# A change to a kernel

A Trainium2 kernel in raw Bass. Each change is traced through the code before it is run; then its result is given, and at the end why.

## The kernel

This version passes the check below. Parts that the changes do not touch are left out, as marked.

~~~python
from contextlib import ExitStack
import concourse.bass as bass
from concourse import mybir
F32 = mybir.dt.float32
I32 = mybir.dt.int32
U8 = mybir.dt.uint8
ALU = mybir.AluOpType
ACT = mybir.ActivationFunctionType
P = 128
FIELDS = 32
QUADS = P // FIELDS
BATCH = 512
DIM = 256
CHUNKS = DIM // P
GROUPS = BATCH // QUADS
SLOTS = FIELDS // QUADS
H1 = 512
H2 = 256
N1 = H1 // P
N2 = H2 // P
DENSE = 16
ROW_BYTES = DIM * 4
BLOCK = 128
BLOCKS = BATCH // BLOCK
BLOCK_GROUPS = BLOCK // QUADS
HOTS = (0, 4, 4, 2)
HOT = max(HOTS)
HOT_CHUNKS = 8
HOT_BATCH = BATCH - BLOCK
UNIT = tuple((l, b) for b in range(BLOCKS - 1) for l in range(HOT - HOTS[b + 1], HOT))
UNITS = len(UNIT)
UNIT_STEPS = HOT_CHUNKS * CHUNKS
MASKS = 3
COLD = tuple(FIELDS - hot for hot in HOTS)
OWN = tuple(QUADS * cold for cold in COLD)
BLOCK_FETCHES = tuple(BLOCK_GROUPS - hot for hot in HOTS)
FIRST_FETCH = tuple(sum(BLOCK_FETCHES[:b]) for b in range(BLOCKS))
FETCHES = sum(BLOCK_FETCHES)
PAIRS = FETCHES // 2
RING = 24
PARTS = tuple((BLOCK_GROUPS * b + first, BLOCK_GROUPS * b + end) for b in range(BLOCKS)
# ... lines 42 to 44 left out
SET = 32
SETS = BLOCK // SET
FIRST_SET = len(PARTS) - SETS
HALF = FIELDS // 2
FOURS = HALF // QUADS
PACKED = FOURS + 1
ALONE = ((3, 15, 0), (2, 11, 60))
MOVED = ((1, 7, 20, 0), (0, 3, 24, 1))
DENSE_ALONE = 104
MOVES = len(ALONE) + len(MOVED)
SINGLE = (43, 83, 109)
SP_ROWS = 320
ACT_ROWS = P * len(SINGLE) - SP_ROWS
ACT_ROW_PAIRS = range(10, 42)
LOAD = 32
GATHERED = tuple(n for n in range(FETCHES) if n not in SINGLE)
FIRST_IDLE_PASSES = (26, 36)
SET_AT = {52: 0, 55: 1}
SUM_AT = {56: 0}
def block_of(fetch):
    return max(b for b in range(BLOCKS) if fetch >= FIRST_FETCH[b])
def group_of(fetch):
    b = block_of(fetch)
    return BLOCK_GROUPS * b + fetch - FIRST_FETCH[b]
def groups_by(pair):
    fetch = 2 * pair + 2
    return group_of(fetch) if fetch < FETCHES else GROUPS
def last_pair(b):
    return (FIRST_FETCH[b] + BLOCK_FETCHES[b]) // 2 - 1
# ... lines 74 to 88 left out
DOTS_AT = dots_by_pair()
MOVE_AT = {**{20 + n: ((0, n),) for n in range(MOVES)}, **{34 + n: ((1, n),) for n in range(MOVES)},
# ... lines 91 to 111 left out
MLP_AT = mlp_stages()
def lookups_by_pair():
    at = {}
    pair = 1
    for unit in range(UNITS):
        first = 0
# ... lines 118 to 122 left out
LOOKUP_AT = lookups_by_pair()
UNIT_END = {unit: pair for pair, (unit, _, end) in LOOKUP_AT.items() if end == UNIT_STEPS}
FIRST_USE = {l: min(n for n, (table, _) in enumerate(UNIT) if table == l) for l, _ in UNIT}
UNIT_START = {unit: pair for pair, (unit, first, _) in LOOKUP_AT.items() if first == 0}
LOAD_AT = {1: ("table", 1, 0), 2: ("table", 1, 1), 4: ("table", 2, 0), 5: ("table", 2, 1), 6: ("ids", 1),
           7: ("table", 3, 0), 8: ("table", 3, 1), 9: ("ids", 2),
           **{10 + n: ("w1_packed", n) for n in range(PACKED)}, 16: ("w2",),
           **{24 + n: ("w1", n) for n in range(SLOTS)}}
def tower_kernel(nc, ids, single_ids, hot_ids, hot_tables, tables, dense, w1, w1_packed, w2, vectors, y):
    with ExitStack() as ctx:
        def sb(name, shape, dt=F32):
            return ctx.enter_context(nc.sbuf_tensor(name, shape, dt))
        def psum(name, shape):
            return ctx.enter_context(nc.psum_tensor(name, shape, F32))
        def sem(name):
            return ctx.enter_context(nc.semaphore(name))
        ids_sb = sb("ids_sb", [P, 2, FETCHES], I32)
        idx = sb("idx", [P, FETCHES], I32)
        ident = sb("ident", [P, P])
# ... lines 142 to 155 left out
        w1_sb = sb("w1_sb", [P, SLOTS, H1])
        w1_packed_sb = sb("w1_packed_sb", [P, PACKED, H1])
        w2_sb = sb("w2_sb", [P, N1, H2])
        vec_sb = sb("vec_sb", [P, N1 + 2 * N2])
        h1 = sb("h1", [P, N1, BLOCK])
        sums = sb("sums", [P, SETS, H1])
        adder = sb("adder", [P, SET])
        h2 = sb("h2", [P, N2, BLOCK])
        y_row = sb("y_row", [1, BATCH])
        single_u8 = single_rows[:].bitcast(U8)
        tables_u8 = tables.rearrange("r d -> (r d)").bitcast(U8)
        b1 = vec_sb[:, 0:N1]
        b2 = vec_sb[:, N1:N1 + N2]
        w3 = vec_sb[:, N1 + N2:N1 + 2 * N2]
        xt_ps = psum("xt_ps", [P, 2, CHUNKS, 2, P])
        gram_ps = psum("gram_ps", [P, 3, 16, FIELDS])
        hot_ps = psum("hot_ps", [P, 4, BLOCK])
        act_ps = psum("act_ps", [P, 4, BLOCK])
        dve_ps = psum("dve_ps", [P, 4, BLOCK])
        h1_ps = [act_ps[:, 0, :], dve_ps[:, 0, :], act_ps[:, 1, :], dve_ps[:, 1, :]]
        h2_ps = [act_ps[:, 2, :], dve_ps[:, 2, :]]
        y_ps = dve_ps[0:1, 3, :]
        hot_bank = hot_ps[:].rearrange("p a b -> p (a b)")
        last_ps = [xt_ps[:, PAIRS % 2, 0, 0, :], hot_ps[:, 0, :]]
        last_shared_ps = [xt_ps[:, PAIRS % 2, 0:1, 0:1, OWN[-1]:P], hot_ps[:, 0:1, OWN[-1]:P].unsqueeze(1)]
        last_banks = [gram_ps[:, n].rearrange("p a b -> p (a b)")[:, 0:H1 // 2]
                      for n in ((len(PARTS) - 2) % 3, (len(PARTS) - 3) % 3)]
        ids_loaded = sem("ids_loaded")
        single_loaded = sem("single_loaded")
        hot_ids_loaded = [sem(f"hot_ids_loaded_{n}") for n in range(BLOCKS - 1)]
        hot_loaded = [[sem(f"hot_loaded_{l}_{n}") for n in range(2)] for l in range(HOT)]
# ... lines 187 to 189 left out
        z_zeroed = sem("z_zeroed")
# ... lines 191 to 203 left out
        hot_copied = sem("hot_copied")
# ... lines 205 to 211 left out
        hot_placed_last = sem("hot_placed_last")
        gram_done = sem("gram_done")
        adder_ready = sem("adder_ready")
        set_done = sem("set_done")
        set_copied = sem("set_copied")
        last_set_done = sem("last_set_done")
        last_set_act = sem("last_set_act")
        last_set_dve = sem("last_set_dve")
        z_dve = sem("z_dve")
        z_act = sem("z_act")
        h1_done = sem("h1_done")
        h1_act = sem("h1_act")
        h1_dve = sem("h1_dve")
        h2_done = sem("h2_done")
        h2_act = sem("h2_act")
        h2_dve = sem("h2_dve")
        y_done = sem("y_done")
        y_copied = sem("y_copied")
        y_stored = sem("y_stored")
        z_by_quad = z[:].rearrange("p s (g q) -> p q g s", q=QUADS)
        def copy_dots(copy, quads, part, piece):
            first, end = PARTS[part]
            for q, jq in [(q, jq) for q in quads for jq in range(QUADS)][piece[0]:piece[1]]:
# ... lines 235 to 246 left out
        def copy_own(copy, pair, places):
            bank = pair % 2
            if block_of(2 * pair) == 0:
                return copy(xt[:, bank, :, places].rearrange("p k l q f -> p (k l q f)"),
                            xt_ps[:, bank, :, places].rearrange("p k l r -> p (k l r)"))
            b = block_of(2 * pair)
            return copy(xt[:, bank, :, places].rearrange("p k l q f -> p (k l) q f")[:, :, :, 0:COLD[b]],
                        xt_ps[:, bank, :, places, 0:OWN[b]].rearrange("p k l (q f) -> p (k l) q f", q=QUADS))
        def copy_shared(copy, fetch, ps, chunks, count):
            b = block_of(fetch)
            field = fetch - FIRST_FETCH[b]
            to = last_xt[:, b - 1, chunks, 0:HOTS[b]].rearrange("p k g q f -> p k (g q) f")
            return copy(to[:, :, :, field:field + count].rearrange("p k s f -> p k f s"), ps)
        def place_hot(copy, pair):
            s = QUADS * group_of(2 * pair) - BLOCK
            b = block_of(2 * pair)
            return copy(xt[:, pair % 2].rearrange("p k l q f -> p k (l q) f")[:, :, :, COLD[b]:FIELDS],
                        hot_xt[:, :, s:s + 2 * QUADS, HOT - HOTS[b]:HOT])
        def place_hot_last(copy, b):
            s = BLOCK * b - QUADS * HOTS[b]
            return copy(last_xt[:, b - 1, :, 0:HOTS[b]].rearrange("p k g q f -> p k (g q) f")[:, :, :, COLD[b]:FIELDS],
                        hot_xt[:, :, s:s + QUADS * HOTS[b], HOT - HOTS[b]:HOT])
        def fetch_rows(engine, kind, lo, hi):
            _, starts = nc.values_load_multi_w_load_instructions(
                row_at[:, lo:hi], engines=[kind], min_val=0, max_val=(tables.shape[0] - 1) * ROW_BYTES,
                skip_runtime_bounds_check_because="each DMA checks its own address against the table's end")
            for n, start in enumerate(starts):
                at, p = divmod(lo + n, P)
                yield engine.dma_start(single_u8[p:p + 1, at, :], tables_u8[bass.ds(start, ROW_BYTES)]
                                       ).then_inc(single_landed[at], 16)
        block = ctx.enter_context(nc.Block())
        @block.sync
        def _(sp):
            sp.dma_start(ids_sb[:], ids).then_inc(ids_loaded, 16)
            sp.dma_start(single_sb[:], single_ids).then_inc(single_loaded, 16)
            sp.wait_ge(row_at_ready, 1)
            for lo in range(0, SP_ROWS, LOAD):
                for _ in fetch_rows(sp, mybir.EngineType.SP, lo, min(lo + LOAD, SP_ROWS)):
                    pass
            sp.wait_ge(y_copied, BLOCKS)
            sp.dma_start(y.rearrange("b o -> o b"), y_row[:]).then_inc(y_stored, 16)
            sp.wait_ge(y_stored, 16)
        @block.gpsimd
        def _(pool):
            nc.gpsimd.iota(hot_number_i[:], pattern=[[1, HOT_CHUNKS]], base=0,
                           channel_multiplier=HOT_CHUNKS).then_inc(numbered, 1)
            nc.gpsimd.memset(ident[:], 0.0).then_inc(ident_zeroed, 1)
            pool.wait_ge(ident_zeroed, 1)
            nc.gpsimd.affine_select(out=ident[:], in_=ident[:], compare_op=ALU.not_equal, fill=1.0,
                                    base=0, pattern=[[-1, P]], channel_multiplier=1).then_inc(ident_ready, 1)
            pool.wait_ge(idx_ready, 1)
            for n, fetch in enumerate(GATHERED):
                if n == RING:
                    pool.wait_ge(idx_ready, 2)
                if n >= RING:
                    pool.wait_ge(transposed, GATHERED[n - RING] + 1)
                pool.indirect_dma_start(rows[:, n % RING, :], None, tables,
                                        bass.IndirectOffsetOnAxis(idx[:, fetch:fetch + 1], 0)
                                        ).then_inc(rows_landed[n % RING], 16)
        @block.tensor
        def _(pe):
            def fetched(fetch):
                if fetch in SINGLE:
                    n = SINGLE.index(fetch)
                    pe.wait_ge(single_landed[n], 16 * P)
                    return single_rows[:, n, :]
                n = GATHERED.index(fetch)
                pe.wait_ge(rows_landed[n % RING], 16 * (n // RING + 1))
                return rows[:, n % RING, :]
            def transpose_fetch(fetch):
                x = fetched(fetch)
                for k in range(CHUNKS):
                    last = nc.tensor.transpose(xt_ps[:, fetch // 2 % 2, k, fetch % 2, :], x[:, P * k:P * (k + 1)],
                                               ident[:])
                last.then_inc(transposed, 1)
# ... lines 322 to 333 left out
            def gram_fetch(fetch):
                gram_group(group_of(fetch), xt[:, fetch // 2 % 2, :, fetch % 2])
            def gram_last(b):
                pe.wait_ge(hot_placed_last, b)
                for n in range(HOTS[b]):
                    gram_group(BLOCK_GROUPS * (b + 1) - HOTS[b] + n, last_xt[:, b - 1, :, n])
            def wait_placed(pair):
                if block_of(2 * pair) > 0:
                    pe.wait_ge(hot_placed, pair - last_pair(0))
            def gram_pair(pair):
                pe.wait_ge(xt_ready, pair + 1)
                wait_placed(pair)
                for place in range(2):
                    gram_fetch(2 * pair + place)
                b = block_of(2 * pair)
                if b and pair == last_pair(b):
                    gram_last(b)
            def look_up(unit, first, end):
                l, b = UNIT[unit]
                for step in range(first, end):
                    k, c = divmod(step, HOT_CHUNKS)
                    if step == 0:
                        pe.wait_ge(mask_ready, unit + 1)
                        if unit:
                            pe.wait_ge(hot_copied, unit)
                    if unit == FIRST_USE[l] and k == 0 and c % (HOT_CHUNKS // 2) == 0:
                        pe.wait_ge(hot_loaded[l][2 * c // HOT_CHUNKS], 16)
                    last = nc.tensor.matmul(hot_ps[:, k, :], hot_sb[:, l, c, P * k:P * (k + 1)],
                                            mask[:, unit % MASKS, c, :],
                                            start=(c == 0), stop=(c == HOT_CHUNKS - 1))
                if end == UNIT_STEPS:
                    last.then_inc(looked_up, 1)
            def idle(passes):
                for _ in range(passes):
                    nc.tensor.transpose(hot_ps[:, 0, :], ident[:], ident[:])
            def h1_part(b, m, n, count):
                if n == 0:
                    if m == 0 and b:
                        pe.wait_ge(h2_act, b)
                    elif m == 1 and b:
                        pe.wait_ge(y_copied, b)
                    elif m >= 2:
                        pe.wait_ge(h1_dve if m % 2 else h1_act, 2 * b + 1)
                if n == 0 and m == 0:
                    parts = sum(end <= BLOCK_GROUPS * (b + 1) for _, end in PARTS)
# ... lines 379 to 389 left out
                                            start=(s == 0), stop=(s == PACKED - 1))
                if n == count - 1:
                    last.then_inc(h1_done, 1)
            def multiply_set(n, ps, features):
                if n == 0:
                    pe.wait_ge(dense_loaded, 16)
                    pe.wait_ge(w1_loaded, 16 * SLOTS)
                pe.wait_ge(z_dve, FIRST_SET + n + 1)
                pe.wait_ge(z_act, FIRST_SET + n + 1)
                first = BLOCK * (BLOCKS - 1) + SET * n
                for s in range(SLOTS):
                    q = s % QUADS
                    last = nc.tensor.matmul(ps[SET * q:SET * (q + 1), :], z[:, s, first:first + SET],
                                            w1_sb[:, s, features], start=(s < QUADS), stop=(s >= QUADS))
                return last
            def first_sets(n):
                if n:
                    pe.wait_ge(set_copied, n)
                multiply_set(n, hot_bank, slice(0, H1)).then_inc(set_done, 1)
            def add_set(n, m):
                return nc.tensor.matmul(h1_ps[m][:, SET * n:SET * (n + 1)], sums[:, n, P * m:P * (m + 1)], adder[:])
            def add_first_set(n):
                pe.wait_ge(h2_act, BLOCKS - 1)
                pe.wait_ge(y_copied, BLOCKS - 1)
                pe.wait_ge(adder_ready, 1)
                pe.wait_ge(set_copied, n + 1)
                for m in range(N1):
                    add_set(n, m)
            def h2_part(b, m):
                if b == 0:
                    pe.wait_ge(w2_loaded, 16)
                pe.wait_ge(h1_act, 2 * b + 2)
                for k in (0, 2, 1, 3):
                    if m == 0 and k % 2:
                        pe.wait_ge(h1_dve, 2 * b + k // 2 + 1)
                    last = nc.tensor.matmul(h2_ps[m], w2_sb[:, k, P * m:P * (m + 1)],
                                            h1[:, k, :], start=(k == 0), stop=(k == N1 - 1))
                last.then_inc(h2_done, 1)
            def y_all(b):
                if b == 0:
                    pe.wait_ge(vec_loaded, 16)
                pe.wait_ge(h2_dve, b + 1)
                for m in reversed(range(N2)):
                    if m == 0:
                        pe.wait_ge(h2_act, b + 1)
                    last = nc.tensor.matmul(y_ps, w3[:, m:m + 1], h2[:, m, :],
                                            start=(m == N2 - 1), stop=(m == 0))
                last.then_inc(y_done, 1)
            def mlp_at(pair):
                for kind, *what in MLP_AT.get(pair, ()):
                    if kind == "h1":
                        h1_part(*what)
                    elif kind == "h2":
                        h2_part(*what)
                    else:
                        y_all(*what)
# ... lines 446 to 450 left out
            for pair in range(1, PAIRS - 1):
# ... lines 452 to 454 left out
                if pair in LOOKUP_AT:
                    look_up(*LOOKUP_AT[pair])
                mlp_at(pair)
                if pair in SET_AT:
                    first_sets(SET_AT[pair])
                if pair in SUM_AT:
                    add_first_set(SUM_AT[pair])
            gram_pair(PAIRS - 2)
            transpose_fetch(FETCHES - 2)
            x = fetched(FETCHES - 1)
            pe.wait_ge(set_copied, 2)
            for k in range(CHUNKS):
                last = nc.tensor.transpose(last_ps[k], x[:, P * k:P * (k + 1)], ident[:])
            last.then_inc(transposed, 1)
            add_first_set(1)
            pe.wait_ge(xt_ready, PAIRS)
            wait_placed(PAIRS - 1)
            gram_fetch(FETCHES - 2)
            pe.wait_ge(xt_last_dve, 1)
            pe.wait_ge(xt_last_act, 1)
            gram_fetch(FETCHES - 1)
            gram_last(BLOCKS - 1)
            first_sets(SETS - 2)
            for n, ps in enumerate(last_banks):
                multiply_set(SETS - 1, ps, slice(H1 // 2 * n, H1 // 2 * (n + 1))).then_inc(last_set_done, 1)
            add_first_set(SETS - 2)
            pe.wait_ge(last_set_dve, 1)
            add_set(SETS - 1, 0)
            pe.wait_ge(last_set_act, 1)
            add_set(SETS - 1, 2).then_inc(h1_done, 2)
            add_set(SETS - 1, 1)
            add_set(SETS - 1, 3).then_inc(h1_done, 2)
            b = BLOCKS - 1
            for m in range(N2):
                h2_part(b, m)
            y_all(b)
        def last_own(copy, k):
            return copy(xt[:, (PAIRS - 1) % 2, k, 1, :, 0:COLD[-1]],
                        last_ps[k][:, 0:OWN[-1]].rearrange("p (q f) -> p q f", q=QUADS))
        def last_shared(copy, k):
            return copy_shared(copy, FETCHES - 1, last_shared_ps[k], slice(k, k + 1), 1)
        @block.vector
        def _(dve):
            dve.wait_ge(ids_loaded, 16)
            for lo, hi in ((0, RING + 1), (RING + 1, FETCHES)):
                nc.vector.tensor_tensor(idx[:, lo:hi], ids_sb[:, 0, lo:hi], ids_sb[:, 1, lo:hi],
                                        ALU.add).then_inc(idx_ready, 1)
            dve.wait_ge(single_loaded, 16)
            nc.vector.tensor_tensor(row_at[:], single_sb[:, 0, :], single_sb[:, 1, :],
                                    ALU.add).then_inc(row_summed, 1)
            dve.wait_ge(row_summed, 1)
            nc.vector.tensor_scalar(row_at[:], row_at[:], ROW_BYTES, None, ALU.mult).then_inc(row_at_ready, 1)
            nc.vector.memset(z_alone[:], 0.0).then_inc(z_zeroed, 1)
            dve.wait_ge(numbered, 1)
            nc.vector.tensor_copy(hot_number[:], hot_number_i[:]).then_inc(number_ready, 1)
            def make_mask(unit):
                l, b = UNIT[unit]
                if unit == 0:
                    dve.wait_ge(number_ready, 1)
                if unit == 0 or b != UNIT[unit - 1][1]:
                    dve.wait_ge(hot_ids_loaded[b], 16)
                if unit >= MASKS:
                    dve.wait_ge(looked_up, unit - MASKS + 1)
                for c in range(HOT_CHUNKS):
                    last = nc.vector.tensor_scalar(mask[:, unit % MASKS, c, :],
                                                   hot_ids_sb[:, b, l, :],
                                                   hot_number[:, c:c + 1], None, ALU.is_equal)
                last.then_inc(mask_ready, 1)
            def copy_pair(pair):
                dve.wait_ge(transposed, 2 * pair + 2)
                if block_of(2 * pair):
                    copy_shared(nc.vector.tensor_copy, 2 * pair, xt_ps[:, pair % 2, :, :, OWN[block_of(2 * pair)]:P],
                                slice(0, CHUNKS), 2)
                copy_own(nc.vector.tensor_copy, pair, slice(0, 2)).then_inc(xt_ready, 1)
            def dots(part, piece):
                dve.wait_ge(gram_done, PARTS[part][1])
                last = copy_dots(nc.vector.tensor_copy, (0, 1), part, piece)
                if piece[1] == 8:
                    last.then_inc(z_dve, 1)
            def h1_relu(b, m):
                dve.wait_ge(h1_done, N1 * b + m + 1)
                nc.vector.tensor_scalar(h1[:, m, :], h1_ps[m], b1[:, m:m + 1], 0.0,
                                        ALU.add, ALU.max).then_inc(h1_dve, 1)
            def h2_relu(b):
                dve.wait_ge(h2_done, N2 * b + 2)
                nc.vector.tensor_scalar(h2[:, 1, :], h2_ps[1], b2[:, 1:2], 0.0,
                                        ALU.add, ALU.max).then_inc(h2_dve, 1)
            def y_copy(b):
                dve.wait_ge(y_done, b + 1)
                nc.vector.tensor_copy(y_row[:, BLOCK * b:BLOCK * (b + 1)], y_ps).then_inc(y_copied, 1)
            def mlp_behind(pair):
                for kind, b, *what in MLP_AT.get(pair - 1, ()):
                    if kind == "h1" and what[0] % 2 and what[1] == what[2] - 1:
                        h1_relu(b, what[0])
                    elif kind == "h2" and what[0] == 1:
                        h2_relu(b)
                    elif kind == "y":
                        y_copy(b)
            for pair in range(PAIRS - 1):
                if pair == 2:
                    dve.wait_ge(vec_loaded, 16)
                mlp_behind(pair)
                copy_pair(pair)
# ... lines 558 to 565 left out
                if pair == UNIT_END[UNITS - 1]:
                    dve.wait_ge(ident_ready, 1)
                    for q in range(QUADS):
                        here = slice(SET * q, SET * (q + 1))
                        last = nc.vector.tensor_copy(adder[here, :], ident[here, here])
                    last.then_inc(adder_ready, 1)
            part = len(PARTS) - 1
            dve.wait_ge(transposed, FETCHES - 1)
            copy_shared(nc.vector.tensor_copy, FETCHES - 2, xt_ps[:, (PAIRS - 1) % 2, :, 0:1, OWN[-1]:P],
                        slice(0, CHUNKS), 1)
            copy_own(nc.vector.tensor_copy, PAIRS - 1, slice(0, 1)).then_inc(xt_ready, 1)
            dve.wait_ge(transposed, FETCHES)
            last_own(nc.vector.tensor_copy, 0)
            last_shared(nc.vector.tensor_copy, 0).then_inc(xt_last_dve, 1)
            dots(part, (0, 8))
            dve.wait_ge(last_set_done, 1)
            nc.vector.tensor_copy(sums[:, SETS - 1, 0:H1 // 2], last_banks[0]).then_inc(last_set_dve, 1)
            b = BLOCKS - 1
            dve.wait_ge(h1_done, N1 * BLOCKS)
            h1_relu(b, 1)
            h1_relu(b, 3)
            h2_relu(b)
            y_copy(b)
        @block.scalar
        def _(act):
            hot_by_row = hot_tables.rearrange("l (p c) d -> l p c d", c=HOT_CHUNKS)
            def load_table(l, n):
                half = slice(n * HOT_CHUNKS // 2, (n + 1) * HOT_CHUNKS // 2)
                act.dma_start(hot_sb[:, l, half, :], hot_by_row[l, :, half, :]).then_inc(hot_loaded[l][n], 16)
            def load_ids(b):
                act.dma_start(hot_ids_sb[:, b].rearrange("p l n -> p (l n)"),
                              hot_ids[b:b + 1, :].to_broadcast([P, HOT * BLOCK])
                              ).then_inc(hot_ids_loaded[b], 16)
            act.wait_ge(ids_loaded, 16)
            load_ids(0)
            act.wait_ge(rows_landed[0], 16)
            load_table(UNIT[0][0], 0)
            load_table(UNIT[0][0], 1)
            act.dma_start(vec_sb[:], vectors).then_inc(vec_loaded, 16)
            act.wait_ge(z_zeroed, 1)
            act.dma_start(z_alone[DENSE_ALONE:DENSE_ALONE + DENSE, :], dense[0:DENSE, 0:BATCH - BLOCK]).then_inc(dense_alone_loaded, 16)
            act.dma_start(z[0:FIELDS, 0, BATCH - BLOCK:BATCH], dense[:, BATCH - BLOCK:BATCH]
                          ).then_inc(dense_loaded, 16)
            def move_dots(b, n):
                if n == 0:
                    parts = sum(end <= BLOCK_GROUPS * (b + 1) for _, end in PARTS)
                    act.wait_ge(z_dve, parts)
                    act.wait_ge(z_act, parts)
                samples = slice(BLOCK * b, BLOCK * (b + 1))
                if n < len(ALONE):
                    quad, count, first = ALONE[n]
                    to = z_alone[first:first + count * FOURS, samples]
                else:
                    quad, count, first, to_quad = MOVED[n - len(ALONE)]
                    first += FIELDS * to_quad
                    to = z[first:first + count, FOURS:SLOTS, samples]
                act.dma_start(to, z[FIELDS * quad:FIELDS * quad + count, 0:FOURS, samples]).then_inc(moved[b], 16)
            def load_at(pair):
                if pair in LOAD_AT:
                    kind, *what = LOAD_AT[pair]
                    act.wait_ge(transposed, 2 * pair)
                    if kind == "table":
                        load_table(*what)
                    elif kind == "ids":
                        load_ids(*what)
                    elif kind == "w1_packed":
                        act.dma_start(w1_packed_sb[:, what[0], :], w1_packed[:, what[0], :]
                                      ).then_inc(w1_packed_loaded, 16)
                    elif kind == "w1":
                        act.dma_start(w1_sb[:, what[0], :], w1[:, what[0], :]).then_inc(w1_loaded, 16)
                    else:
                        act.dma_start(w2_sb[:], w2.rearrange("(k p) n -> p k n", p=P)).then_inc(w2_loaded, 16)
            def all_rows():
                for lo in range(SP_ROWS, SP_ROWS + ACT_ROWS, LOAD):
                    yield from fetch_rows(act, mybir.EngineType.Activation, lo,
                                          min(lo + LOAD, SP_ROWS + ACT_ROWS))
            rows_left = all_rows()
            def some_rows(pair):
                if pair in ACT_ROW_PAIRS:
                    if pair == ACT_ROW_PAIRS[0]:
                        act.wait_ge(row_at_ready, 1)
                    for _ in range(ACT_ROWS // len(ACT_ROW_PAIRS)):
                        next(rows_left)
            def copy_looked_up(unit):
                l, b = UNIT[unit]
                act.wait_ge(looked_up, unit + 1)
                nc.scalar.copy(hot_xt[:, :, BLOCK * b:BLOCK * (b + 1), l], hot_ps[:, 0:CHUNKS, :]
                               ).then_inc(hot_copied, 1)
            def copy_set(n):
                act.wait_ge(set_done, n + 1)
                nc.scalar.copy(sums[:, n, :], hot_bank).then_inc(set_copied, 1)
            def place(pair):
                if block_of(2 * pair):
                    act.wait_ge(hot_copied, sum(HOTS[:block_of(2 * pair) + 1]))
                    act.wait_ge(gram_done, groups_by(pair - 2))
                    place_hot(nc.scalar.copy, pair).then_inc(hot_placed, 1)
                    b = block_of(2 * pair)
                    if 2 * pair == FIRST_FETCH[b]:
                        place_hot_last(nc.scalar.copy, b).then_inc(hot_placed_last, 1)
            def dots(part, piece):
                act.wait_ge(gram_done, PARTS[part][1])
                last = copy_dots(nc.scalar.copy, (2, 3), part, piece)
                if piece[1] == 8:
                    last.then_inc(z_act, 1)
            def h1_relu(b, m, wait=True):
                if wait:
                    act.wait_ge(h1_done, N1 * b + m + 1)
                nc.scalar.activation(h1[:, m, :], h1_ps[m], ACT.Relu, bias=b1[:, m:m + 1]).then_inc(h1_act, 1)
            def h2_relu(b):
                act.wait_ge(h2_done, N2 * b + 1)
                nc.scalar.activation(h2[:, 0, :], h2_ps[0], ACT.Relu, bias=b2[:, 0:1]).then_inc(h2_act, 1)
            def mlp_behind(pair):
                for kind, b, *what in MLP_AT.get(pair - 1, ()):
                    if kind == "h1" and what[0] % 2 == 0 and what[1] == what[2] - 1:
                        h1_relu(b, what[0])
                    elif kind == "h2" and what[0] == 0:
                        h2_relu(b)
            for pair in range(PAIRS - 1):
                mlp_behind(pair)
                for unit in range(UNITS):
                    if UNIT_END[unit] == pair - 1:
                        copy_looked_up(unit)
                place(pair + 1)
                if pair == 2:
                    act.wait_ge(vec_loaded, 16)
                for part, piece in DOTS_AT.get(pair, ()):
                    dots(part, piece)
                if pair - 1 in SET_AT:
                    copy_set(SET_AT[pair - 1])
                for b, n in MOVE_AT.get(pair, ()):
                    move_dots(b, n)
                load_at(pair)
                some_rows(pair)
            part = len(PARTS) - 1
            act.wait_ge(transposed, FETCHES)
            last_own(nc.scalar.copy, 1)
            last_shared(nc.scalar.copy, 1).then_inc(xt_last_act, 1)
            dots(part, (0, 8))
            copy_set(SETS - 2)
            act.wait_ge(last_set_done, 2)
            nc.scalar.copy(sums[:, SETS - 1, H1 // 2:H1], last_banks[1]).then_inc(last_set_act, 1)
            b = BLOCKS - 1
            act.wait_ge(h1_done, N1 * b + N1 // 2)
            h1_relu(b, 0, False)
            h1_relu(b, 2, False)
            h2_relu(b)
def interaction_weights(w_top1, order):
    import numpy as np
    out = np.zeros((QUADS, FIELDS, SLOTS, w_top1.shape[1]), w_top1.dtype)
    number = np.zeros((FIELDS, FIELDS), np.int64)
    i, j = np.triu_indices(FIELDS, k=1)
    number[i, j] = number[j, i] = np.arange(len(i))
    out[j // SLOTS, i, j % SLOTS] = w_top1[number[order[i], order[j]]]
    out[0, :DENSE, 0] = w_top1[len(i):]
    return out.reshape(P, SLOTS, -1)
def packed_weights(w_top1, order):
    import numpy as np
    out = np.zeros((P, PACKED, w_top1.shape[1]), w_top1.dtype)
    number = np.zeros((FIELDS, FIELDS), np.int64)
    i, j = np.triu_indices(FIELDS, k=1)
    number[i, j] = number[j, i] = np.arange(len(i))
    alone = {quad: first for quad, _, first in ALONE}
    free = {quad: FIELDS * to + first for quad, _, first, to in MOVED}
    for a, b in zip(i, j):
        h, quad, s = b // HALF, b % HALF // FOURS, b % FOURS
        if h:
            at = (FIELDS * quad + a, s)
        elif quad in free:
            at = (free[quad] + a, s)
        else:
            at = (alone[quad] + FOURS * a + s, FOURS)
        out[at] = w_top1[number[order[a], order[b]]]
    out[DENSE_ALONE:DENSE_ALONE + DENSE, FOURS] = w_top1[len(i):]
    return out
def kernel(**inputs):
# ... lines 741 to 744 left out
    tables = [a[f"tbl_{f}"] for f in range(FIELDS)]
    starts = np.cumsum([0] + [len(t) for t in tables[:-1]]).astype(np.int32)
    by_size = sorted(range(FIELDS), key=lambda f: len(tables[f]))
    order = np.array(sorted(by_size[HOT:]) + by_size[:HOT])
# ... lines 749 to 757 left out
    ids = np.stack([a["ids"][sample, field], starts[field]], axis=1)
    dense = np.zeros((FIELDS, BATCH), a["dense_ctx"].dtype)
    dense[:DENSE] = a["dense_ctx"].T
    arrays = {
# ... lines 762 to 766 left out
                                                                    tables[f].dtype)]) for f in order[FIELDS - HOT:]]),
        "tables": np.concatenate(tables, axis=0),
        "dense": dense,
        "w1": interaction_weights(a["W_top1"], order),
        "w1_packed": packed_weights(a["W_top1"], order),
        "w2": np.ascontiguousarray(a["W_top2"]),
        "vectors": np.ascontiguousarray(np.concatenate(
            [a[n].reshape(-1, P) for n in ("b_top1", "b_top2", "W_top3")], axis=0).T),
    }
    nc = bacc.Bacc("TRN2", target_bir_lowering=False, num_devices=1)
    args = [nc.dram_tensor(name, x.shape, mybir.dt.from_np(x.dtype), kind="ExternalInput").ap()
            for name, x in arrays.items()]
    y = nc.dram_tensor("y", (BATCH, 1), F32, kind="ExternalOutput").ap()
# ... lines 780 to 783 left out
~~~

## The check

Each version is built for the chip and then run in the instruction-level simulator with its race detector on. The run must end, and the outputs must be finite and agree with the reference within bounds. A version can fail by a data race, a semaphore race, a deadlock, NaN or inf, wrong values, a read of memory that it has not written, or a refusal by the build. The simulator fills memory that was never written with NaN and refuses most reads of bytes that still belong to an earlier tile.

## Change 1, to the kernel above

~~~diff
--- before.py
+++ after.py
@@ -59,8 +59,9 @@
 LOAD = 32
 GATHERED = tuple(n for n in range(FETCHES) if n not in SINGLE)
 FIRST_IDLE_PASSES = (26, 36)
-SET_AT = {52: 0, 55: 1}
-SUM_AT = {56: 0}
+WIDE = H2 // QUADS
+TAIL = H2 + WIDE
+SETS_AT = {52: ("h1", 0), 53: ("turn", 0), 54: ("h2", 0), 55: ("h1", 1), 56: ("turn", 1), 57: ("h2", 1)}
 def block_of(fetch):
     return max(b for b in range(BLOCKS) if fetch >= FIRST_FETCH[b])
 def group_of(fetch):
@@ -124,11 +125,12 @@
 UNIT_END = {unit: pair for pair, (unit, _, end) in LOOKUP_AT.items() if end == UNIT_STEPS}
 FIRST_USE = {l: min(n for n, (table, _) in enumerate(UNIT) if table == l) for l, _ in UNIT}
 UNIT_START = {unit: pair for pair, (unit, first, _) in LOOKUP_AT.items() if first == 0}
-LOAD_AT = {1: ("table", 1, 0), 2: ("table", 1, 1), 4: ("table", 2, 0), 5: ("table", 2, 1), 6: ("ids", 1),
+TAIL_AT = 17
+LOAD_AT = {TAIL_AT: ("tail",), 1: ("table", 1, 0), 2: ("table", 1, 1), 4: ("table", 2, 0), 5: ("table", 2, 1), 6: ("ids", 1),
            7: ("table", 3, 0), 8: ("table", 3, 1), 9: ("ids", 2),
            **{10 + n: ("w1_packed", n) for n in range(PACKED)}, 16: ("w2",),
            **{24 + n: ("w1", n) for n in range(SLOTS)}}
-def tower_kernel(nc, ids, single_ids, hot_ids, hot_tables, tables, dense, w1, w1_packed, w2, vectors, y):
+def tower_kernel(nc, ids, single_ids, hot_ids, hot_tables, tables, dense, w1, w1_packed, w2, vectors, tail, y):
     with ExitStack() as ctx:
         def sb(name, shape, dt=F32):
             return ctx.enter_context(nc.sbuf_tensor(name, shape, dt))
@@ -158,7 +160,12 @@
         w2_sb = sb("w2_sb", [P, N1, H2])
         vec_sb = sb("vec_sb", [P, N1 + 2 * N2])
         h1 = sb("h1", [P, N1, BLOCK])
-        sums = sb("sums", [P, SETS, H1])
+        tail_sb = sb("tail_sb", [P, TAIL])
+        set_sums = sb("set_sums", [P, SETS, P])
+        set_h1 = sb("set_h1", [P, SETS, QUADS, SET])
+        set_terms = sb("set_terms", [P, SETS, WIDE])
+        set_parts = sb("set_parts", [P, SETS])
+        first_row = sb("first_row", [P, SET])
         adder = sb("adder", [P, SET])
         h2 = sb("h2", [P, N2, BLOCK])
         y_row = sb("y_row", [1, BATCH])
@@ -167,6 +174,8 @@
         b1 = vec_sb[:, 0:N1]
         b2 = vec_sb[:, N1:N1 + N2]
         w3 = vec_sb[:, N1 + N2:N1 + 2 * N2]
+        b2_row = tail_sb[:, 0:H2]
+        w3_wide = tail_sb[:, H2:TAIL]
         xt_ps = psum("xt_ps", [P, 2, CHUNKS, 2, P])
         gram_ps = psum("gram_ps", [P, 3, 16, FIELDS])
         hot_ps = psum("hot_ps", [P, 4, BLOCK])
@@ -175,11 +184,14 @@
         h1_ps = [act_ps[:, 0, :], dve_ps[:, 0, :], act_ps[:, 1, :], dve_ps[:, 1, :]]
         h2_ps = [act_ps[:, 2, :], dve_ps[:, 2, :]]
         y_ps = dve_ps[0:1, 3, :]
-        hot_bank = hot_ps[:].rearrange("p a b -> p (a b)")
         last_ps = [xt_ps[:, PAIRS % 2, 0, 0, :], hot_ps[:, 0, :]]
         last_shared_ps = [xt_ps[:, PAIRS % 2, 0:1, 0:1, OWN[-1]:P], hot_ps[:, 0:1, OWN[-1]:P].unsqueeze(1)]
-        last_banks = [gram_ps[:, n].rearrange("p a b -> p (a b)")[:, 0:H1 // 2]
+        last_banks = [gram_ps[:, n].rearrange("p a b -> p (a b)")[:, 0:P]
                       for n in ((len(PARTS) - 2) % 3, (len(PARTS) - 3) % 3)]
+        set_sum_ps = [hot_ps[:, 2, :], hot_ps[:, 3, :], hot_ps[:, 1, :], last_banks[0]]
+        set_turned_ps = [act_ps[:, 3, :]] * (SETS - 1) + [last_banks[1]]
+        set_h2_ps = [dve_ps[:, n % 2, 0:WIDE] for n in range(SETS)]
+        set_y_ps = [y_ps[:, SET * n:SET * (n + 1)] for n in range(SETS)]
         ids_loaded = sem("ids_loaded")
         single_loaded = sem("single_loaded")
         hot_ids_loaded = [sem(f"hot_ids_loaded_{n}") for n in range(BLOCKS - 1)]
@@ -212,11 +224,16 @@
         hot_placed_last = sem("hot_placed_last")
         gram_done = sem("gram_done")
         adder_ready = sem("adder_ready")
-        set_done = sem("set_done")
+        tail_loaded = sem("tail_loaded")
+        set_summed = sem("set_summed")
         set_copied = sem("set_copied")
-        last_set_done = sem("last_set_done")
-        last_set_act = sem("last_set_act")
-        last_set_dve = sem("last_set_dve")
+        last_copied_dve = sem("last_copied_dve")
+        set_turned = sem("set_turned")
+        set_h1_act = sem("set_h1_act")
+        last_h1_dve = sem("last_h1_dve")
+        set_h2_done = sem("set_h2_done")
+        set_parts_dve = sem("set_parts_dve")
+        set_y_done = sem("set_y_done")
         z_dve = sem("z_dve")
         z_act = sem("z_act")
         h1_done = sem("h1_done")
@@ -283,7 +300,7 @@
             for lo in range(0, SP_ROWS, LOAD):
                 for _ in fetch_rows(sp, mybir.EngineType.SP, lo, min(lo + LOAD, SP_ROWS)):
                     pass
-            sp.wait_ge(y_copied, BLOCKS)
+            sp.wait_ge(y_copied, BLOCKS + 1)
             sp.dma_start(y.rearrange("b o -> o b"), y_row[:]).then_inc(y_stored, 16)
             sp.wait_ge(y_stored, 16)
         @block.gpsimd
@@ -390,31 +407,63 @@
                                             start=(s == 0), stop=(s == PACKED - 1))
                 if n == count - 1:
                     last.then_inc(h1_done, 1)
-            def multiply_set(n, ps, features):
+            def set_h1_sums(n):
                 if n == 0:
                     pe.wait_ge(dense_loaded, 16)
                     pe.wait_ge(w1_loaded, 16 * SLOTS)
+                    pe.wait_ge(hot_copied, UNITS)
                 pe.wait_ge(z_dve, FIRST_SET + n + 1)
                 pe.wait_ge(z_act, FIRST_SET + n + 1)
                 first = BLOCK * (BLOCKS - 1) + SET * n
                 for s in range(SLOTS):
-                    q = s % QUADS
-                    last = nc.tensor.matmul(ps[SET * q:SET * (q + 1), :], z[:, s, first:first + SET],
-                                            w1_sb[:, s, features], start=(s < QUADS), stop=(s >= QUADS))
-                return last
-            def first_sets(n):
-                if n:
-                    pe.wait_ge(set_copied, n)
-                multiply_set(n, hot_bank, slice(0, H1)).then_inc(set_done, 1)
-            def add_set(n, m):
-                return nc.tensor.matmul(h1_ps[m][:, SET * n:SET * (n + 1)], sums[:, n, P * m:P * (m + 1)], adder[:])
-            def add_first_set(n):
-                pe.wait_ge(h2_act, BLOCKS - 1)
-                pe.wait_ge(y_copied, BLOCKS - 1)
-                pe.wait_ge(adder_ready, 1)
+                    for m in range(N1):
+                        last = nc.tensor.matmul(set_sum_ps[n][SET * m:SET * (m + 1), :], z[:, s, first:first + SET],
+                                                w1_sb[:, s, P * m:P * (m + 1)],
+                                                start=(s == 0), stop=(s == SLOTS - 1))
+                last.then_inc(set_summed, 1)
+            def set_turn(n):
                 pe.wait_ge(set_copied, n + 1)
-                for m in range(N1):
-                    add_set(n, m)
+                if n == SETS - 1:
+                    pe.wait_ge(last_copied_dve, 1)
+                elif n:
+                    pe.wait_ge(set_h1_act, n)
+                nc.tensor.transpose(set_turned_ps[n], set_sums[:, n, :], ident[:]).then_inc(set_turned, 1)
+            def set_h2(n):
+                if n == 0:
+                    pe.wait_ge(tail_loaded, 16)
+                    pe.wait_ge(adder_ready, 1)
+                    pe.wait_ge(h1_dve, 2 * (BLOCKS - 1))
+                if n >= 2:
+                    pe.wait_ge(set_parts_dve, n - 1)
+                for t in range(QUADS):
+                    nc.tensor.matmul(set_h2_ps[n][SET * t:SET * (t + 1), :], first_row[:],
+                                     b2_row[:, WIDE * t:WIDE * (t + 1)], start=True, stop=False)
+                if n == SETS - 1:
+                    pe.wait_ge(last_h1_dve, 1)
+                else:
+                    pe.wait_ge(set_h1_act, n + 1)
+                for k in range(N1):
+                    if n == SETS - 1 and k == N1 // 2:
+                        pe.wait_ge(set_h1_act, n + 1)
+                    for t in range(QUADS):
+                        last = nc.tensor.matmul(set_h2_ps[n][SET * t:SET * (t + 1), :], set_h1[:, n, k, :],
+                                                w2_sb[:, k, WIDE * t:WIDE * (t + 1)],
+                                                start=False, stop=(k == N1 - 1))
+                last.then_inc(set_h2_done, 1)
+            def set_y(n):
+                if n == 0:
+                    pe.wait_ge(y_copied, BLOCKS - 1)
+                pe.wait_ge(set_parts_dve, n + 1)
+                nc.tensor.matmul(set_y_ps[n], set_parts[:, n:n + 1], adder[:]).then_inc(set_y_done, 1)
+            def set_at(pair):
+                if pair in SETS_AT:
+                    kind, n = SETS_AT[pair]
+                    if kind == "h1":
+                        set_h1_sums(n)
+                    elif kind == "turn":
+                        set_turn(n)
+                    else:
+                        set_h2(n)
             def h2_part(b, m):
                 if b == 0:
                     pe.wait_ge(w2_loaded, 16)
@@ -455,18 +504,13 @@
                 if pair in LOOKUP_AT:
                     look_up(*LOOKUP_AT[pair])
                 mlp_at(pair)
-                if pair in SET_AT:
-                    first_sets(SET_AT[pair])
-                if pair in SUM_AT:
-                    add_first_set(SUM_AT[pair])
+                set_at(pair)
             gram_pair(PAIRS - 2)
             transpose_fetch(FETCHES - 2)
             x = fetched(FETCHES - 1)
-            pe.wait_ge(set_copied, 2)
             for k in range(CHUNKS):
                 last = nc.tensor.transpose(last_ps[k], x[:, P * k:P * (k + 1)], ident[:])
             last.then_inc(transposed, 1)
-            add_first_set(1)
             pe.wait_ge(xt_ready, PAIRS)
             wait_placed(PAIRS - 1)
             gram_fetch(FETCHES - 2)
@@ -474,20 +518,16 @@
             pe.wait_ge(xt_last_act, 1)
             gram_fetch(FETCHES - 1)
             gram_last(BLOCKS - 1)
-            first_sets(SETS - 2)
-            for n, ps in enumerate(last_banks):
-                multiply_set(SETS - 1, ps, slice(H1 // 2 * n, H1 // 2 * (n + 1))).then_inc(last_set_done, 1)
-            add_first_set(SETS - 2)
-            pe.wait_ge(last_set_dve, 1)
-            add_set(SETS - 1, 0)
-            pe.wait_ge(last_set_act, 1)
-            add_set(SETS - 1, 2).then_inc(h1_done, 2)
-            add_set(SETS - 1, 1)
-            add_set(SETS - 1, 3).then_inc(h1_done, 2)
-            b = BLOCKS - 1
-            for m in range(N2):
-                h2_part(b, m)
-            y_all(b)
+            set_h1_sums(SETS - 2)
+            set_h1_sums(SETS - 1)
+            set_turn(SETS - 2)
+            set_turn(SETS - 1)
+            set_y(0)
+            set_y(1)
+            set_h2(SETS - 2)
+            set_h2(SETS - 1)
+            set_y(SETS - 2)
+            set_y(SETS - 1)
         def last_own(copy, k):
             return copy(xt[:, (PAIRS - 1) % 2, k, 1, :, 0:COLD[-1]],
                         last_ps[k][:, 0:OWN[-1]].rearrange("p (q f) -> p q f", q=QUADS))
@@ -505,6 +545,7 @@
             dve.wait_ge(row_summed, 1)
             nc.vector.tensor_scalar(row_at[:], row_at[:], ROW_BYTES, None, ALU.mult).then_inc(row_at_ready, 1)
             nc.vector.memset(z_alone[:], 0.0).then_inc(z_zeroed, 1)
+            nc.vector.memset(z[0:FIELDS, 0, BATCH - BLOCK:BATCH], 1.0).then_inc(z_zeroed, 1)
             dve.wait_ge(numbered, 1)
             nc.vector.tensor_copy(hot_number[:], hot_number_i[:]).then_inc(number_ready, 1)
             def make_mask(unit):
@@ -542,7 +583,15 @@
             def y_copy(b):
                 dve.wait_ge(y_done, b + 1)
                 nc.vector.tensor_copy(y_row[:, BLOCK * b:BLOCK * (b + 1)], y_ps).then_inc(y_copied, 1)
+            def set_sum_terms(n):
+                if n == 0:
+                    dve.wait_ge(tail_loaded, 16)
+                dve.wait_ge(set_h2_done, n + 1)
+                nc.vector.scalar_tensor_tensor(set_terms[:, n, :], set_h2_ps[n], 0.0, w3_wide, ALU.max, ALU.mult,
+                                               accum_out=set_parts[:, n:n + 1]).then_inc(set_parts_dve, 1)
             def mlp_behind(pair):
+                if SETS_AT.get(pair - 1, ("", 0))[0] == "h2":
+                    set_sum_terms(SETS_AT[pair - 1][1])
                 for kind, b, *what in MLP_AT.get(pair - 1, ()):
                     if kind == "h1" and what[0] % 2 and what[1] == what[2] - 1:
                         h1_relu(b, what[0])
@@ -567,8 +616,9 @@
                     dve.wait_ge(ident_ready, 1)
                     for q in range(QUADS):
                         here = slice(SET * q, SET * (q + 1))
-                        last = nc.vector.tensor_copy(adder[here, :], ident[here, here])
-                    last.then_inc(adder_ready, 1)
+                        nc.vector.tensor_copy(adder[here, :], ident[here, here])
+                    nc.vector.tensor_copy(first_row[:], ident[:, 0:1].to_broadcast([P, SET])
+                                          ).then_inc(adder_ready, 1)
             part = len(PARTS) - 1
             dve.wait_ge(transposed, FETCHES - 1)
             copy_shared(nc.vector.tensor_copy, FETCHES - 2, xt_ps[:, (PAIRS - 1) % 2, :, 0:1, OWN[-1]:P],
@@ -578,14 +628,20 @@
             last_own(nc.vector.tensor_copy, 0)
             last_shared(nc.vector.tensor_copy, 0).then_inc(xt_last_dve, 1)
             dots(part, (0, 8))
-            dve.wait_ge(last_set_done, 1)
-            nc.vector.tensor_copy(sums[:, SETS - 1, 0:H1 // 2], last_banks[0]).then_inc(last_set_dve, 1)
-            b = BLOCKS - 1
-            dve.wait_ge(h1_done, N1 * BLOCKS)
-            h1_relu(b, 1)
-            h1_relu(b, 3)
-            h2_relu(b)
-            y_copy(b)
+            set_sum_terms(1)
+            n = SETS - 1
+            dve.wait_ge(set_summed, SETS)
+            nc.vector.tensor_copy(set_sums[:, n, 0:P // 2], set_sum_ps[n][:, 0:P // 2]).then_inc(last_copied_dve, 1)
+            dve.wait_ge(set_turned, SETS)
+            nc.vector.tensor_scalar(set_h1[:, n, 0:N1 // 2].rearrange("p m s -> p (m s)"),
+                                    set_turned_ps[n][:, 0:P // 2], 0.0, None, ALU.max).then_inc(last_h1_dve, 1)
+            set_sum_terms(SETS - 2)
+            set_sum_terms(SETS - 1)
+            first = BLOCK * (BLOCKS - 1)
+            for lo, hi in ((0, SETS - 1), (SETS - 1, SETS)):
+                dve.wait_ge(set_y_done, hi)
+                nc.vector.tensor_copy(y_row[:, first + SET * lo:first + SET * hi], y_ps[:, SET * lo:SET * hi]
+                                      ).then_inc(y_copied, 1)
         @block.scalar
         def _(act):
             hot_by_row = hot_tables.rearrange("l (p c) d -> l p c d", c=HOT_CHUNKS)
@@ -604,7 +660,8 @@
             act.dma_start(vec_sb[:], vectors).then_inc(vec_loaded, 16)
             act.wait_ge(z_zeroed, 1)
             act.dma_start(z_alone[DENSE_ALONE:DENSE_ALONE + DENSE, :], dense[0:DENSE, 0:BATCH - BLOCK]).then_inc(dense_alone_loaded, 16)
-            act.dma_start(z[0:FIELDS, 0, BATCH - BLOCK:BATCH], dense[:, BATCH - BLOCK:BATCH]
+            act.wait_ge(z_zeroed, 2)
+            act.dma_start(z[0:DENSE, 0, BATCH - BLOCK:BATCH], dense[0:DENSE, BATCH - BLOCK:BATCH]
                           ).then_inc(dense_loaded, 16)
             def move_dots(b, n):
                 if n == 0:
@@ -633,6 +690,8 @@
                                       ).then_inc(w1_packed_loaded, 16)
                     elif kind == "w1":
                         act.dma_start(w1_sb[:, what[0], :], w1[:, what[0], :]).then_inc(w1_loaded, 16)
+                    elif kind == "tail":
+                        act.dma_start(tail_sb[:], tail).then_inc(tail_loaded, 16)
                     else:
                         act.dma_start(w2_sb[:], w2.rearrange("(k p) n -> p k n", p=P)).then_inc(w2_loaded, 16)
             def all_rows():
@@ -651,9 +710,14 @@
                 act.wait_ge(looked_up, unit + 1)
                 nc.scalar.copy(hot_xt[:, :, BLOCK * b:BLOCK * (b + 1), l], hot_ps[:, 0:CHUNKS, :]
                                ).then_inc(hot_copied, 1)
-            def copy_set(n):
-                act.wait_ge(set_done, n + 1)
-                nc.scalar.copy(sums[:, n, :], hot_bank).then_inc(set_copied, 1)
+            def copy_set(n, columns=slice(0, P)):
+                act.wait_ge(set_summed, n + 1)
+                nc.scalar.copy(set_sums[:, n, columns], set_sum_ps[n][:, columns]).then_inc(set_copied, 1)
+            def set_relu(n, columns=slice(0, N1)):
+                act.wait_ge(set_turned, n + 1)
+                nc.scalar.activation(set_h1[:, n, columns].rearrange("p m s -> p (m s)"),
+                                     set_turned_ps[n][:, SET * columns.start:SET * columns.stop],
+                                     ACT.Relu).then_inc(set_h1_act, 1)
             def place(pair):
                 if block_of(2 * pair):
                     act.wait_ge(hot_copied, sum(HOTS[:block_of(2 * pair) + 1]))
@@ -680,6 +744,12 @@
                         h1_relu(b, what[0])
                     elif kind == "h2" and what[0] == 0:
                         h2_relu(b)
+                if pair - 1 in SETS_AT:
+                    kind, n = SETS_AT[pair - 1]
+                    if kind == "h1":
+                        copy_set(n)
+                    elif kind == "turn":
+                        set_relu(n)
             for pair in range(PAIRS - 1):
                 mlp_behind(pair)
                 for unit in range(UNITS):
@@ -690,8 +760,6 @@
                     act.wait_ge(vec_loaded, 16)
                 for part, piece in DOTS_AT.get(pair, ()):
                     dots(part, piece)
-                if pair - 1 in SET_AT:
-                    copy_set(SET_AT[pair - 1])
                 for b, n in MOVE_AT.get(pair, ()):
                     move_dots(b, n)
                 load_at(pair)
@@ -702,14 +770,10 @@
             last_shared(nc.scalar.copy, 1).then_inc(xt_last_act, 1)
             dots(part, (0, 8))
             copy_set(SETS - 2)
-            act.wait_ge(last_set_done, 2)
-            nc.scalar.copy(sums[:, SETS - 1, H1 // 2:H1], last_banks[1]).then_inc(last_set_act, 1)
-            b = BLOCKS - 1
-            act.wait_ge(h1_done, N1 * b + N1 // 2)
-            h1_relu(b, 0, False)
-            h1_relu(b, 2, False)
-            h2_relu(b)
-def interaction_weights(w_top1, order):
+            copy_set(SETS - 1, slice(P // 2, P))
+            set_relu(SETS - 2)
+            set_relu(SETS - 1, slice(N1 // 2, N1))
+def interaction_weights(w_top1, b_top1, order):
     import numpy as np
     out = np.zeros((QUADS, FIELDS, SLOTS, w_top1.shape[1]), w_top1.dtype)
     number = np.zeros((FIELDS, FIELDS), np.int64)
@@ -717,6 +781,7 @@
     number[i, j] = number[j, i] = np.arange(len(i))
     out[j // SLOTS, i, j % SLOTS] = w_top1[number[order[i], order[j]]]
     out[0, :DENSE, 0] = w_top1[len(i):]
+    out[0, DENSE, 0] = b_top1
     return out.reshape(P, SLOTS, -1)
 def packed_weights(w_top1, order):
     import numpy as np
@@ -767,12 +832,16 @@
                                                                     tables[f].dtype)]) for f in order[FIELDS - HOT:]]),
         "tables": np.concatenate(tables, axis=0),
         "dense": dense,
-        "w1": interaction_weights(a["W_top1"], order),
+        "w1": interaction_weights(a["W_top1"], a["b_top1"], order),
         "w1_packed": packed_weights(a["W_top1"], order),
         "w2": np.ascontiguousarray(a["W_top2"]),
         "vectors": np.ascontiguousarray(np.concatenate(
             [a[n].reshape(-1, P) for n in ("b_top1", "b_top2", "W_top3")], axis=0).T),
     }
+    tail = np.zeros((P, TAIL), a["b_top2"].dtype)
+    tail[0, :H2] = a["b_top2"]
+    tail[:, H2:] = np.repeat(a["W_top3"].reshape(QUADS, WIDE), SET, axis=0)
+    arrays["tail"] = tail
     nc = bacc.Bacc("TRN2", target_bir_lowering=False, num_devices=1)
     args = [nc.dram_tensor(name, x.shape, mybir.dt.from_np(x.dtype), kind="ExternalInput").ap()
             for name, x in arrays.items()]
~~~

### Trace

1. The diff in order.
 - Constants: WIDE = 256 // 4 = 64, TAIL = 320. SETS_AT covers pairs 52 to 57 and LOAD_AT gains key 17.
 - SBUF: `sums` becomes tail_sb, set_sums, set_h1, set_terms, set_parts and first_row.
 - PSUM views: sets 0 to 2 sum into hot_ps slices 2, 3, 1, and set 3 into last_banks[0]. Turned sets go to act_ps slice 3 or last_banks[1]. Second-layer sets go to dve_ps slices 0 and 1, and outputs to slices of y_ps.
 - Semaphores: set_done and last_set_* are replaced; sync waits for y_copied BLOCKS + 1.
 - PE: set_h1_sums, set_turn, set_h2 and set_y replace multiply_set and add_set; the tail is reordered.
 - DVE: a second memset, first_row, set_sum_terms and a new tail.
 - ACT: dense load on 16 rows, tail load, copy_set and set_relu moved into mlp_behind, a new tail.
 - Host: b_top1 in row 16 of w1, and the tail array.

2. Space. Old sums: 4·512·4 = 8192 bytes per partition. New: 1280 + 2048 + 2048 + 1024 + 16 + 128 = 6544. SBUF shrinks, and PSUM only has new views.

3. Bias of the first layer. `memset(z[0:FIELDS, 0, ...], 1.0)` raises z_zeroed to 2, and ACT waits for 2 before the DMA to z[0:DENSE]. Row 16 stays 1.0 against `out[0, DENSE, 0] = b_top1`. Rows 17 to 31 meet zero weights, since j = 0 has no i below it. The two increments come from one in-order engine. Do the multiplications see the memset? dense_loaded follows it through ACT's wait, and PE waits for dense_loaded. copy_dots is partly left out, but these rows already held dense data in the passing kernel.

4. Shapes of a set. For n = 0, m = 0..3, the output [32, 128] goes to partitions 32m of hot_ps[:, 2, :]; each start clears its own quadrant. The transpose gives partition p, column 32m + s, and set_h1[:, n, k, :] is the [128, 32] stationary operand. w2 columns 64t give [32, 64] in quadrant t. first_row is ident column 0, so b2_row adds b_top2 from row 0 alone. w3_wide row 32t + s holds W_top3[64t..]. set_parts times adder sums over t and gives [1, 32]. The arithmetic agrees, provided accum_out adds. The Trainium skill does not say how this builder folds that output, so nothing rests on it.

5. First reads of new buffers. tail_sb is loaded once at pair 17, a free key beside 10..14, 16 and 24..31; tail_loaded is waited for by PE in set_h2(0) and by DVE in set_sum_terms(0). first_row is the last DVE copy before adder_ready, and the adder copies precede it in the same queue. w2_loaded was waited for by h2_part(0). Nothing is read unwritten.

6. Removed waits. `pe.wait_ge(set_copied, 2)` guarded the last transpose into hot_ps. set_turn(1) at pair 56 waits for set_copied 2, before that transpose, so the guard survives. hot_copied UNITS now guards the first write. set_h1_sums(2) writes hot_ps[:, 1] after xt_last_act, so ACT has left that bank.

7. Deadlock? PE pair 52 raises set_summed to 1, and ACT copies it at pair 53; PE pair 53 turns it, ACT pair 54 applies relu, and PE pair 54 multiplies. DVE pair 55 waits for set_h2_done 1. Each step finds its producer a pair earlier. The copy now stands before ACT's dots of the same pair; whether set 0's dots come at pair 53 is in dots_by_pair, left out, so nothing is claimed.

8. The end count. y_copied gets 3 from the earlier blocks and 2 from the tail loop, 5 = BLOCKS + 1. y_row[384:480] and [480:512] are both written. That closes the store.

9. PSUM banks. dve_ps is [128, 4, 128] fp32, 2048 bytes, one bank. set_h2_ps[2] = dve_ps[:, 0, 0:64], set_h2_ps[3] = dve_ps[:, 1, 0:64] and y_ps are therefore the same bank. The Trainium skill's PSUM page says two engines on one bank and quadrant at once collide even at disjoint columns, and that guarding must be by bank and quadrant, not by address.
 In the main loop: is set_h2(1) at pair 57 behind DVE's read of set 0? DVE issues set_sum_terms(0) at pair 55, before later copy_pair increments of xt_ready. The exact gram call of that pair is left out, but its wait would be on those increments, so no finding is made there.

10. Early tail. set_y(0) follows set_turn(3), which waits for last_copied_dve; that DVE copy stands after set_sum_terms(1). DVE has thus left dve_ps.

11. Late tail, with numbers. PE order: set_h2(2), set_h2(3), set_y(2), set_y(3). set_h2(2) ends with set_h2_done = 3. Then set_h2(3) does `pe.wait_ge(set_parts_dve, n - 1)`, that is 2, already met by sets 0 and 1. Its four bias matmuls write dve_ps[:, 1, 0:64] in all four quadrants. DVE, after last_h1_dve, runs set_sum_terms(2): `dve.wait_ge(set_h2_done, n + 1)`, that is 3, then reads dve_ps[:, 0, 0:64] in all four quadrants. Does anything order the two? The later last_h1_dve wait concerns an instruction before that read, and set_h1_act comes from ACT. Nothing makes set_h2(3) wait for set_parts_dve 3. PE writes and DVE reads the same bank and quadrants, unordered.

12. Does it recur? set_y(2) waits for set_parts_dve 3 and writes partition 0 of the same bank, while set_sum_terms(3) needs only set_h2_done 4, raised before set_y(2), and reads quadrant 0. Again unordered. set_y(3) waits for set_parts_dve 4 and writes y_ps[96:128], while DVE, with set_y_done 3, reads y_ps[0:96]. Unordered too.

13. Two readers. DVE copies set_sum_ps[3][:, 0:64] while ACT copies columns 64:128 of the same bank, both after set_summed 4; set_turned_ps[3] is split likewise. The skill counts read against read as a collision. By contrast, the replaced tail gave the two engines separate last_banks and kept PE off a bank being read.

14. Byte overlap. Without the bank rule, slots 0 and 1 of dve_ps are disjoint from y_ps, set 2's reuse of slot 0 waits for set_parts_dve 1, and set 3's of slot 1 for 2. By bytes alone the tail is ordered. The fault is entirely one of banks.

15. Weighing. The values agree, the counts close, and no unwritten read shows. The write of set_h2(3) against the DVE read of set 2 is met first among the PE conflicts, with set_y(2) and set_y(3) after it. The forecast is a PSUM bank conflict reported as a data race; the remaining doubt is whether the detector judges by bank or by byte.

Verdict before the run: it fails with a data race (chance of passing: 36 in 100).

### Result

The version failed with a data race.

~~~text
PsumBankConflict: PSUM bank conflict (core 0): Activation READ(act_ps) and the earlier PE WRITE(act_ps) both use PSUM bank 6, partitions 0-31, and nothing orders them: the earlier instruction is PE instruction #1471 and engine Activation is only synchronized with PE instructions through #1466.
Prior Instruction I-3234 :  PE Matmult wait:S[set_copied]>=1 out=[dt.float32@act_ps_set+384:[[512, 128], [1, 128]]] in=[dt.float32@ident_set:[[128, 128], [1, 128]], dt.float32@set_sums_set:[[512, 128], [1, 128]]] start_tensor_calc=True stop_tensor_calc=True is_transpose=True tile_size=(128, 128) tile_position=(0, 0)  update:S[set_turned]++1
Current Instruction I-4572 : ACT Activation wait:S[h2_done]>=5 out=[dt.float32@h2_set:[[256, 128], [1, 128]]] in=[dt.float32@act_ps_set+256:[[512, 128], [1, 128]], dt.float32@vec_sb_set+4:[[8, 128], [1, 1]], 1, 0] func=ActivationFunctionType.Relu  update:S[h2_act]++1
~~~

## Trying a fix

The message pairs PE's transpose from `set_turn(0)` (#1471), which writes `act_ps` slice 3, with ACT's `h2_relu(2)`, which reads slice 2. Both use bank 6. ACT waits for `h2_done` 5, which orders it only through #1466. `SETS_AT` starts the turn at pair 53 with only `set_copied` 1 awaited, so the four instructions between are likely `h2_part(2, 1)`. The turn must wait for `h2_act` 3; pair 54 leaves ACT a pair to supply it.

The same slip stands in `dve_ps`: `set_h2(0)` does not wait for block 2's `y_copied`, later `set_h2` calls overlap DVE's read of the previous set, and `set_y(2)` and `set_y(3)` overlap reads. Moving the multiplication to pair 56 lets `y_copied` 3 guard it. The last set's two readers also share a bank; partition halves put them in different quadrants.

~~~diff
--- before.py
+++ after.py
@@ -62,5 +62,5 @@
 WIDE = H2 // QUADS
 TAIL = H2 + WIDE
-SETS_AT = {52: ("h1", 0), 53: ("turn", 0), 54: ("h2", 0), 55: ("h1", 1), 56: ("turn", 1), 57: ("h2", 1)}
+SETS_AT = {52: (("h1", 0),), 54: (("turn", 0),), 55: (("h1", 1),), 56: (("turn", 1), ("h2", 0)), 57: (("h2", 1),)}
 def block_of(fetch):
     return max(b for b in range(BLOCKS) if fetch >= FIRST_FETCH[b])
@@ -301,5 +301,5 @@
                 for _ in fetch_rows(sp, mybir.EngineType.SP, lo, min(lo + LOAD, SP_ROWS)):
                     pass
-            sp.wait_ge(y_copied, BLOCKS + 1)
+            sp.wait_ge(y_copied, BLOCKS)
             sp.dma_start(y.rearrange("b o -> o b"), y_row[:]).then_inc(y_stored, 16)
             sp.wait_ge(y_stored, 16)
@@ -423,4 +423,5 @@
                 last.then_inc(set_summed, 1)
             def set_turn(n):
+                pe.wait_ge(h2_act, BLOCKS - 1)
                 pe.wait_ge(set_copied, n + 1)
                 if n == SETS - 1:
@@ -433,7 +434,7 @@
                     pe.wait_ge(tail_loaded, 16)
                     pe.wait_ge(adder_ready, 1)
-                    pe.wait_ge(h1_dve, 2 * (BLOCKS - 1))
-                if n >= 2:
-                    pe.wait_ge(set_parts_dve, n - 1)
+                    pe.wait_ge(y_copied, BLOCKS - 1)
+                if n:
+                    pe.wait_ge(set_parts_dve, n)
                 for t in range(QUADS):
                     nc.tensor.matmul(set_h2_ps[n][SET * t:SET * (t + 1), :], first_row[:],
@@ -441,9 +442,6 @@
                 if n == SETS - 1:
                     pe.wait_ge(last_h1_dve, 1)
-                else:
-                    pe.wait_ge(set_h1_act, n + 1)
+                pe.wait_ge(set_h1_act, n + 1)
                 for k in range(N1):
-                    if n == SETS - 1 and k == N1 // 2:
-                        pe.wait_ge(set_h1_act, n + 1)
                     for t in range(QUADS):
                         last = nc.tensor.matmul(set_h2_ps[n][SET * t:SET * (t + 1), :], set_h1[:, n, k, :],
@@ -454,9 +452,8 @@
                 if n == 0:
                     pe.wait_ge(y_copied, BLOCKS - 1)
-                pe.wait_ge(set_parts_dve, n + 1)
+                pe.wait_ge(set_parts_dve, n // 2 * 2 + 2)
                 nc.tensor.matmul(set_y_ps[n], set_parts[:, n:n + 1], adder[:]).then_inc(set_y_done, 1)
             def set_at(pair):
-                if pair in SETS_AT:
-                    kind, n = SETS_AT[pair]
+                for kind, n in SETS_AT.get(pair, ()):
                     if kind == "h1":
                         set_h1_sums(n)
@@ -591,6 +588,7 @@
                                                accum_out=set_parts[:, n:n + 1]).then_inc(set_parts_dve, 1)
             def mlp_behind(pair):
-                if SETS_AT.get(pair - 1, ("", 0))[0] == "h2":
-                    set_sum_terms(SETS_AT[pair - 1][1])
+                for kind, n in SETS_AT.get(pair - 1, ()):
+                    if kind == "h2":
+                        set_sum_terms(n)
                 for kind, b, *what in MLP_AT.get(pair - 1, ()):
                     if kind == "h1" and what[0] % 2 and what[1] == what[2] - 1:
@@ -632,15 +630,13 @@
             n = SETS - 1
             dve.wait_ge(set_summed, SETS)
-            nc.vector.tensor_copy(set_sums[:, n, 0:P // 2], set_sum_ps[n][:, 0:P // 2]).then_inc(last_copied_dve, 1)
+            nc.vector.tensor_copy(set_sums[0:P // 2, n, :], set_sum_ps[n][0:P // 2, :]).then_inc(last_copied_dve, 1)
             dve.wait_ge(set_turned, SETS)
-            nc.vector.tensor_scalar(set_h1[:, n, 0:N1 // 2].rearrange("p m s -> p (m s)"),
-                                    set_turned_ps[n][:, 0:P // 2], 0.0, None, ALU.max).then_inc(last_h1_dve, 1)
+            nc.vector.tensor_scalar(set_h1[0:P // 2, n].rearrange("p m s -> p (m s)"),
+                                    set_turned_ps[n][0:P // 2, :], 0.0, None, ALU.max).then_inc(last_h1_dve, 1)
             set_sum_terms(SETS - 2)
             set_sum_terms(SETS - 1)
             first = BLOCK * (BLOCKS - 1)
-            for lo, hi in ((0, SETS - 1), (SETS - 1, SETS)):
-                dve.wait_ge(set_y_done, hi)
-                nc.vector.tensor_copy(y_row[:, first + SET * lo:first + SET * hi], y_ps[:, SET * lo:SET * hi]
-                                      ).then_inc(y_copied, 1)
+            dve.wait_ge(set_y_done, SETS)
+            nc.vector.tensor_copy(y_row[:, first:BATCH], y_ps).then_inc(y_copied, 1)
         @block.scalar
         def _(act):
@@ -711,11 +707,11 @@
                 nc.scalar.copy(hot_xt[:, :, BLOCK * b:BLOCK * (b + 1), l], hot_ps[:, 0:CHUNKS, :]
                                ).then_inc(hot_copied, 1)
-            def copy_set(n, columns=slice(0, P)):
+            def copy_set(n, rows_of=slice(0, P)):
                 act.wait_ge(set_summed, n + 1)
-                nc.scalar.copy(set_sums[:, n, columns], set_sum_ps[n][:, columns]).then_inc(set_copied, 1)
-            def set_relu(n, columns=slice(0, N1)):
+                nc.scalar.copy(set_sums[rows_of, n, :], set_sum_ps[n][rows_of, :]).then_inc(set_copied, 1)
+            def set_relu(n, rows_of=slice(0, P)):
                 act.wait_ge(set_turned, n + 1)
-                nc.scalar.activation(set_h1[:, n, columns].rearrange("p m s -> p (m s)"),
-                                     set_turned_ps[n][:, SET * columns.start:SET * columns.stop],
+                nc.scalar.activation(set_h1[rows_of, n].rearrange("p m s -> p (m s)"),
+                                     set_turned_ps[n][rows_of, :],
                                      ACT.Relu).then_inc(set_h1_act, 1)
             def place(pair):
@@ -745,6 +741,5 @@
                     elif kind == "h2" and what[0] == 0:
                         h2_relu(b)
-                if pair - 1 in SETS_AT:
-                    kind, n = SETS_AT[pair - 1]
+                for kind, n in SETS_AT.get(pair - 1, ()):
                     if kind == "h1":
                         copy_set(n)
@@ -773,5 +768,5 @@
             copy_set(SETS - 1, slice(P // 2, P))
             set_relu(SETS - 2)
-            set_relu(SETS - 1, slice(N1 // 2, N1))
+            set_relu(SETS - 1, slice(P // 2, P))
 def interaction_weights(w_top1, b_top1, order):
     import numpy as np
~~~

Each PE write into `act_ps` or `dve_ps` now follows the read before it, and `set_y(2)` waits for `set_parts_dve` 4. DVE copies the last outputs once after `set_y_done` 4, so `y_copied` ends at BLOCKS. The last set's readers are split at partition 64. The main risk is a deadlock if the left-out schedule puts block 2's output or set 1's dots later than supposed; the accumulator's arithmetic is a smaller doubt. Chance of passing: 76 in 100.

The patched version passed the check.

The run confirms that the check's bank conflict is gone and no deadlock follows; the version was not run on a chip. The patch cures the fault; its tail hunks were not tested alone. "later `set_h2` calls overlap" is too wide: printed waits order `set_h2(2)` and leave `set_h2(3)` open. Whether `set_h2(0)` met block 2's output copy and `set_h2(1)` met the read of set 0 rests on left-out lines, as do the chosen pairs. It gives up an earlier `set_turn(0)` and `set_h2(0)`, the split output copy and half-ready products.

## Why change 1 failed

The rule comes from the Trainium skill's PSUM page: two engines on one bank and quadrant must be ordered, even at disjoint columns. In the passing kernel `add_first_set` held `pe.wait_ge(h2_act, BLOCKS - 1)`, and change 1 deleted it. A chip could be harmed if the accesses overlap in time: the skill measured a PE write against a ScalarE read as an error, with mostly wrong data for the reader.

The trace in hindsight. The forecast was right, but by another pair than the reported one: the trace had the bank rule and applied it to dve_ps (step 9) and the last set's banks (step 13), not to act_ps.

Step 15, "met first among the PE conflicts", is false: `set_turn(0)` at pair 53 was reported, long before `set_h2(3)`. Step 6 listed only the `set_copied` wait among the removed ones and missed the `h2_act` and `y_copied` waits of `add_first_set`. Step 7's "Each step finds its producer a pair earlier" does not fit its own numbers: PE pair 53 waits for the copy of ACT pair 53, and PE pair 54 for the relu of ACT pair 54. The failure does not turn on this.

The detector judges by bank: columns 384 on and 256 on are disjoint, which settles the doubt of step 15.

The conflicts of steps 11 to 13 were never reported, since the failing run stopped earlier. The patched version orders the first two groups and splits the two readers by partition, so its pass does not show whether the check would have refused each of them.

To carry over. When a change moves matmul or transpose outputs into spare columns of a PSUM tensor, check every other engine still reading or writing that 2 KiB bank in the same 32-partition quadrants, and list each deleted wait that ordered PE behind those accesses.
